# A change to a kernel

A Trainium2 kernel in Tile for eight cores. Each change is traced through the code before it is run; then its result is given, and at the end why.

## The inputs

From the reference program:

~~~python
kernel_name = 'mk_sandwich_d1_jaxref_r8_d74506'
~~~

The reference program's inputs, by name, type and shape, before any split over the cores:

~~~text
L0_attn_x: bfloat16 [16, 256, 128]
L0_attn_w_qkv: bfloat16 [384, 128]
L0_attn_b_qkv: bfloat16 [384]
L0_attn_w_o: bfloat16 [128, 128]
L0_attn_b_o: bfloat16 [128]
L0_ffn_Wqkv: bfloat16 [384, 128]
L0_ffn_bqkv: bfloat16 [384]
L0_ffn_Wo: bfloat16 [128, 128]
L0_ffn_bo: bfloat16 [128]
L0_ffn_g1: bfloat16 [128]
L0_ffn_be1: bfloat16 [128]
L0_ffn_g2: bfloat16 [128]
L0_ffn_be2: bfloat16 [128]
L0_ffn_Wg: bfloat16 [8, 128]
L0_ffn_W1: bfloat16 [8, 128, 512]
L0_ffn_b1: bfloat16 [8, 512]
L0_ffn_W2: bfloat16 [8, 512, 128]
L0_ffn_b2: bfloat16 [8, 128]
~~~

## The kernel

This version passes the check below.

~~~python
from contextlib import ExitStack
import ml_dtypes
import numpy as np
import concourse.bass as bass
import concourse.tile as tile
from concourse import mybir
from concourse.kernels.custom_comms.mesh import tile_mesh_allgather_device, tile_mesh_alltoall_device
F32 = mybir.dt.float32
BF16 = mybir.dt.bfloat16
F16 = mybir.dt.float16
ALU = mybir.AluOpType
AF = mybir.ActivationFunctionType
AX = mybir.AxisListType
EPS = 1e-5
GROUPS = [list(range(8))]
LN_EXP_SET = 6
LEAD = 5
BIG = 1e30
CAP = 80
OVER = 16
NSLOT = 8 * CAP
NONE = 2000.0
def input_shard_spec():
    return {"L0_attn_x": (("core_a", "core_b", "hbm"), None, None)}
def _consts():
    p = np.arange(128)
    eye = np.eye(128)
    pos = p % 8
    bf = np.zeros((128, 7, 128), np.float32)
    bf[:, 0] = eye
    bf[:, 1] = eye - 1.0 / 128
    bf[:, 2] = p[:, None] < p[None, :]
    bf[:, 3] = 1.0
    for r in range(8):
        bf[r, 4] = pos == r
        bf[r, 5] = -1e30 * (pos != r)
    blk = np.zeros((128, 4, CAP), np.float32)
    for c in range(4):
        blk[c, c] = 1.0
    own = np.zeros((128, 128), np.float32)
    for e in range(8):
        own[e, OVER * e : OVER * e + OVER] = 1.0
    for e in range(2):
        bf[e, 6, 64 * e : 64 * e + 64] = 1.0
    base = np.zeros((128, 2, 8), np.float32)
    base[0] = float(CAP) * np.arange(8)
    bf = np.concatenate([bf.reshape(128, -1), base.reshape(128, -1), own, blk.reshape(128, -1)], 1)
    f32 = np.zeros((128, 128 + 4 + 6 + 16), np.float32)
    f32[:, 0:128] = eye - 1.0 / 128
    for k in range(4):
        f32[:, 128 + k] = (p % 32) // 8 == k
        f32[:, 132 + k] = CAP * (2 * k + p // 64) + p % 64
    f32[:, 136] = CAP * (p // OVER) + 64 + p % OVER
    f32[:, 138:154] = np.tile(8.0 - np.arange(8), 2)[None, :]
    h = np.zeros((128, NSLOT + 256), np.float16)
    h[:, :NSLOT] = np.arange(NSLOT)[None, :]
    h[:, NSLOT : NSLOT + 128] = eye
    h[:, NSLOT + 128 :] = 1.0
    return bf.astype(ml_dtypes.bfloat16), f32, h
def kernel(tc: tile.TileContext, ins: dict, outs: list) -> None:
    nc = tc.nc
    out = outs[0]
    x = ins["L0_attn_x"]
    cb_np, cf_np, ch_np = _consts()
    cb_d = nc.inline_tensor(cb_np, name="cb")
    cf_d = nc.inline_tensor(cf_np, name="cf")
    ch_d = nc.inline_tensor(ch_np, name="ch")
    V, A, G, T = nc.vector, nc.scalar, nc.gpsimd, nc.tensor
    with (
        tc.tile_pool(name="const", bufs=1) as cp,
        tc.tile_pool(name="work", bufs=1) as wk,
        tc.tile_pool(name="rot", bufs=3) as rot,
        tc.tile_pool(name="psa", bufs=2, space=bass.MemoryType.PSUM) as psa,
        tc.tile_pool(name="psp", bufs=1, space=bass.MemoryType.PSUM) as psp,
        ExitStack() as st1,
    ):
        A.add_instruction(
            mybir.InstLoadActFuncSet(
                name=nc.get_next_instruction_name(), engine=mybir.EngineType.Activation,
                act_func_set_id=LN_EXP_SET, ins=[], outs=[],
            )
        )
        psb = st1.enter_context(tc.tile_pool(name="psb", bufs=2, space=bass.MemoryType.PSUM))
        def acc(dt=F32, n=512):
            return psa.tile([128, n], dt, name="acc", tag="acc")
        def bank(which, dt=F32, n=512):
            return psp.tile([128, n], dt, name=which, tag=which)
        def wt(shape, dt, name):
            return wk.tile(shape, dt, name=name)
        x0 = wt([128, 4, 128], BF16, "x0")
        nc.sync.dma_start(out=x0[:].rearrange("p b d -> p (b d)"), in_=x[:, :, :].rearrange("s (n b) d -> (s n) (b d)", b=4))
        cb = cp.tile([128, cb_np.shape[1]], BF16, name="cb")
        nc.scalar.dma_start(out=cb[:, 0:256], in_=cb_d[:, 0:256])
        ident, cen, tri, ones_b, mskl, mskr = (cb[:, 128 * k : 128 * k + 128] for k in range(6))
        base16 = cb[:, 896:912]
        own = cb[0:8, 912:1040]
        blk = cb[:, 1040 : 1040 + 4 * CAP]
        blkT = cb[:, 768:896]
        wq1 = cp.tile([128, 3, 128], BF16, name="wq1")
        nc.scalar.dma_start(out=wq1[:], in_=ins["L0_attn_w_qkv"][:, :].rearrange("(t p) d -> p t d", p=128))
        brow = cp.tile([12, 128], BF16, name="brow")
        nc.sync.dma_start(out=brow[0:3, :], in_=ins["L0_attn_b_qkv"][:].rearrange("(t p) -> t p", p=128))
        cf = cp.tile([128, cf_np.shape[1]], F32, name="cf")
        G.dma_start(out=cf[:, 128:], in_=cf_d[:, 128:])
        wo1 = cp.tile([128, 128], BF16, name="wo1")
        nc.scalar.dma_start(out=wo1[:], in_=ins["L0_attn_w_o"][:, :])
        nc.sync.dma_start(out=brow[3:6, :], in_=ins["L0_ffn_bqkv"][:].rearrange("(t p) -> t p", p=128))
        wq2 = cp.tile([128, 3, 128], BF16, name="wq2")
        G.dma_start(out=wq2[:], in_=ins["L0_ffn_Wqkv"][:, :].rearrange("(t p) d -> p t d", p=128))
        wo2 = cp.tile([128, 128], BF16, name="wo2")
        G.dma_start(out=wo2[:], in_=ins["L0_ffn_Wo"][:, :])
        wg = cp.tile([8, 128], BF16, name="wg")
        G.dma_start(out=wg[:], in_=ins["L0_ffn_Wg"][:, :])
        G.dma_start(out=cf[:, 0:128], in_=cf_d[:, 0:128])
        for k, nm in enumerate(("L0_attn_b_o", "L0_ffn_bo", "L0_ffn_g1", "L0_ffn_be1")):
            nc.sync.dma_start(out=brow[6 + k : 7 + k, :], in_=ins[nm][:].unsqueeze(0))
        nc.sync.dma_start(out=cb[:, 256:], in_=cb_d[:, 256:])
        gb = cp.tile([128, 4, 128], BF16, name="gb")
        for k, nm in enumerate(("L0_ffn_g1", "L0_ffn_be1", "L0_ffn_g2", "L0_ffn_be2")):
            nc.sync.dma_start(out=gb[:, k, :], in_=ins[nm][:].partition_broadcast(128))
        ch = cp.tile([128, ch_np.shape[1]], F16, name="ch")
        nc.sync.dma_start(out=ch[:], in_=ch_d[:, :])
        iota, ident16, ones16 = ch[:, 0:NSLOT], ch[:, NSLOT : NSLOT + 128], ch[:, NSLOT + 128 :]
        b1p = cp.tile([128, 8, 128], BF16, name="b1p")
        G.memset(b1p[:], 0.0)
        nc.sync.dma_start(out=b1p[0:4, :, :], in_=ins["L0_ffn_b1"][:, :].rearrange("e (c f) -> c e f", c=4))
        b2p = cp.tile([128, 4, 128], BF16, name="b2p")
        G.memset(b2p[:], 0.0)
        nc.sync.dma_start(out=b2p[0:2, :, :], in_=ins["L0_ffn_b2"][:, :].rearrange("(k e) d -> e k d", e=2))
        b2r = cp.tile([8, 128], BF16, name="b2r")
        nc.sync.dma_start(out=b2r[:], in_=ins["L0_ffn_b2"][:, :])
        w1 = cp.tile([128, 8, 512], BF16, name="w1")
        nc.sync.dma_start(out=w1[:], in_=ins["L0_ffn_W1"][:, :, :].rearrange("e d f -> d e f"))
        w2 = cp.tile([128, 32, 128], BF16, name="w2")
        nc.sync.dma_start(out=w2[:], in_=ins["L0_ffn_W2"][:, :, :].rearrange("e (c p) d -> p (e c) d", p=128))
        epsc = cp.tile([128, 1], F32, name="epsc")
        V.memset(epsc[:], EPS)
        mhalf = cp.tile([128, 2], F32, name="mhalf")
        V.memset(mhalf[:], -0.5)
        def moments(src, n, name):
            st = wt([128, n, 6], F32, name + "_st")
            mv = wt([128, n, 2], F32, name + "_mv")
            for b in range(n):
                V.bn_stats(out=st[:, b, :], in_=src[:, b, :])
            for b in range(n):
                V.bn_aggr(out=mv[:, b, :], in_=st[:, b, :])
            return mv
        def rstd(mv, n, name, between=None):
            ln = wt([128, n], F32, name + "_ln")
            rs = wt([128, n], F32, name + "_rs")
            A.activation(out=ln[:], in_=mv[:, :, 1], func=AF.Ln, bias=epsc[:])
            if between:
                between()
            A.activation(out=rs[:], in_=ln[:], func=AF.Exp, scale=-0.5)
            return rs
        def stats(src, n, name):
            mv = moments(src, n, name)
            return mv, rstd(mv, n, name)
        def norm(eng, dst, src, mv, rs, b):
            eng.tensor_scalar(
                out=dst, in0=src, scalar1=mv[:, b, 0:1], scalar2=rs[:, b : b + 1], op0=ALU.subtract, op1=ALU.mult
            )
        turn = iter(range(100))
        def crit(dt=F32, n=512):
            return bank("po%d" % (next(turn) % 2), dt, n)
        a32 = wt([128, 4, 128], F32, "a32")
        a16 = wt([128, 4, 128], BF16, "a16")
        alo = wt([128, 2, 128], BF16, "alo")
        def cpt(shape, dt, name):
            return cp.tile(shape, dt, name=name)
        bc, bcb = cpt([128, 12], F32, "bc"), cpt([128, 12], BF16, "bcb")
        wo1T, wq2T, wo2T = cpt([128, 128], BF16, "wo1T"), cpt([128, 3, 128], BF16, "wq2T"), cpt([128, 128], BF16, "wo2T")
        wgT, wgp, bo2c = cpt([128, 8], BF16, "wgT"), cpt([128, 8], F32, "wgp"), cpt([128, 1], F32, "bo2c")
        bo1b = cpt([128, 128], F32, "bo1b")
        bo1p, bo2p = cpt([128, 128], BF16, "bo1p"), cpt([128, 128], BF16, "bo2p")
        gch, gcl, goh, gol = (cpt([128, 8], BF16, n) for n in ("gch", "gcl", "goh", "gol"))
        colb, lc = cpt([128, 2, 128], BF16, "colb"), cpt([128, 8], F32, "lc")
        G.memset(bo1p[:], 0.0)
        G.memset(bo2p[:], 0.0)
        def prep():
            pb = acc(BF16, 1024)
            T.transpose(pb[:, 0:12], brow[:], ident[0:12, 0:12])
            pw = acc()
            T.matmul(pw[:, 0:128], lhsT=wo1[:], rhs=cen, start=True, stop=True)
            A.copy(out=bc[:, 0:10], in_=pb[:, 0:10])
            A.copy(out=bcb[:, 0:10], in_=pb[:, 0:10])
            A.copy(out=wo1T[:], in_=pw[:, 0:128])
            yield
            pw = acc()
            T.matmul(pw[0:1, 0:128], lhsT=bcb[:, 2:3], rhs=wo1T[:], start=True, stop=False)
            T.matmul(pw[0:1, 0:128], lhsT=bcb[:, 6:7], rhs=cen, start=False, stop=True)
            V.tensor_copy(out=bo1p[0:1, :], in_=pw[0:1, 0:128])
            yield
            pw = acc()
            T.matmul(pw[:, 0:128], lhsT=ones_b, rhs=bo1p[:], start=True, stop=True)
            V.tensor_copy(out=bo1b[:], in_=pw[:, 0:128])
            yield
            pt = acc(BF16, 1024)
            for t in range(3):
                T.transpose(pt[:, 128 * t : 128 * t + 128], wq2[:, t, :], ident)
            V.tensor_copy(out=wq2T[:].rearrange("p t e -> p (t e)"), in_=pt[:, 0:384])
            yield
            pb = acc(BF16, 1024)
            T.transpose(pb[:, 0:128], wo2[:], ident)
            T.transpose(pb[:, 128:136], wg[:], ident[0:8, 0:8])
            V.tensor_copy(out=wo2T[:], in_=pb[:, 0:128])
            V.tensor_copy(out=wgT[:], in_=pb[:, 128:136])
            V.tensor_scalar(out=wgp[:], in0=pb[:, 128:136], scalar1=bc[:, 8:9], scalar2=None, op0=ALU.mult)
            V.tensor_copy(out=colb[:, 1, :], in_=bc[:, 9:10].to_broadcast([128, 128]))
            yield
            pw = acc()
            T.matmul(pw[:, 0:8], lhsT=cf[:, 0:128], rhs=wgp[:], start=True, stop=True)
            V.tensor_copy(out=gch[:], in_=pw[:, 0:8])
            V.tensor_tensor(out=gcl[:], in0=pw[:, 0:8], in1=gch[:], op=ALU.subtract)
            yield
            pw = acc()
            T.matmul(pw[0:1, 0:128], lhsT=bcb[:, 5:6], rhs=wo2T[:], start=True, stop=False)
            T.matmul(pw[0:1, 0:128], lhsT=bcb[:, 7:8], rhs=ident, start=False, stop=True)
            V.tensor_copy(out=bo2p[0:1, :], in_=pw[0:1, 0:128])
            yield
            pw = acc()
            T.matmul(pw[:, 0:1], lhsT=wo2T[:], rhs=bcb[:, 5:6], start=True, stop=True)
            V.tensor_tensor(out=bo2c[:], in0=pw[:, 0:1], in1=bc[:, 7:8], op=ALU.add)
            V.tensor_copy(out=colb[:, 0, :], in_=bo2c[:].to_broadcast([128, 128]))
            yield
            pw = acc()
            T.matmul(pw[:, 0:8], lhsT=wo2[:], rhs=gch[:], start=True, stop=False)
            T.matmul(pw[:, 0:8], lhsT=wo2[:], rhs=gcl[:], start=False, stop=True)
            V.tensor_copy(out=goh[:], in_=pw[:, 0:8])
            V.tensor_tensor(out=gol[:], in0=pw[:, 0:8], in1=goh[:], op=ALU.subtract)
            yield
            pw = acc()
            T.matmul(pw[:, 0:8], lhsT=colb[:, 1, :], rhs=wgT[:], start=True, stop=True)
            V.tensor_copy(out=lc[:], in_=pw[:, 0:8])
            yield
        kT = wt([128, 512], BF16, "kT")
        qb = wt([128, 512], BF16, "qb")
        q4 = wt([128, 4, 512], BF16, "q4")
        vA = wt([128, 4, 16, 9], BF16, "vA")
        G.memset(vA[:, :, :, 8:9], 1.0)
        aT3 = wt([128, 2, 4, 64], BF16, "aT")
        aT = aT3[:].rearrange("p s b t -> p (s b t)")
        wq1T = cp.tile([128, 3, 128], BF16, name="wq1T")
        bc1 = cp.tile([128, 3], F32, name="bc1")
        pieces = prep()
        pqk = {}
        def masked_q(cs):
            for k in range(4):
                V.tensor_scalar(out=q4[:, k, cs], in0=qb[:, cs], scalar1=cf[:, 128 + k : 129 + k], scalar2=None, op0=ALU.mult)
        def qk(s, pq, pk):
            cs = slice(256 * s, 256 * s + 256)
            T.matmul(pq[:, 0:256], lhsT=wq1T[:, 0, :], rhs=aT[:, cs], start=True, stop=True)
            T.matmul(pk[:, 0:256], lhsT=wq1T[:, 1, :], rhs=aT[:, cs], start=True, stop=True)
            A.activation(out=kT[:, cs], in_=pk[:, 0:256], func=AF.Identity, bias=bc1[:, 1:2])
            V.tensor_scalar(out=qb[:, cs], in0=pq[:, 0:256], scalar1=bc1[:, 0:1], scalar2=None, op0=ALU.add)
        def values(s):
            pv = acc()
            for m in range(2):
                t = 2 * s + m
                T.matmul(pv[:, 128 * m : 128 * m + 128], lhsT=aT[:, 128 * t : 128 * t + 128], rhs=wq1T[:, 2, :], start=True, stop=True)
            V.tensor_copy(out=vA[:, 2 * s : 2 * s + 2, :, 0:8], in_=pv[:, 0:256].rearrange("p (t h c) -> p t h c", t=2, h=16))
        def setup():
            pt = crit(BF16, 1024)
            for t in range(3):
                T.transpose(pt[:, 128 * t : 128 * t + 128], wq1[:, t, :], ident)
            mv, rs = stats(x0, 4, "ln0")
            A.copy(out=wq1T[:].rearrange("p t e -> p (t e)"), in_=pt[:, 0:384])
            pb = acc(BF16, 1024)
            T.transpose(pb[:, 0:3], brow[0:3, :], ident[0:3, 0:3])
            A.copy(out=bc1[:], in_=pb[:, 0:3])
            for b in range(4):
                norm(V, a16[:, b, :], x0[:, b, :], mv, rs, b)
            pt = crit(BF16, 1024)
            for b in range(4):
                T.transpose(pt[:, 128 * b : 128 * b + 128], a16[:, b, :], ident)
            for s in range(2):
                (V.tensor_copy if s == 0 else A.copy)(
                    out=aT3[:, s], in_=pt[:, 0:512].rearrange("p (b s n) -> p s b n", b=4, s=2)[:, s],
                )
            next(pieces)
            big = [psb.tile([128, 1024], F32, name="pqk", tag="big") for _ in range(2)]
            qk(0, big[0], big[1])
            masked_q(slice(0, 128))
            qk(1, crit(), crit())
            values(0)
            scores(0)
            scores(1)
            next(pieces)
            masked_q(slice(256, 384))
            values(1)
            return mv, rs
        SC1 = float(1.0 / np.sqrt(np.float32(128)))
        SC2 = float(1.0 / np.sqrt(32.0))
        sct = {}
        steps = [(s, ip, m) for s in range(2) for ip in range(2) for m in range(2)]
        def scores(n):
            g, (s, ip, m) = n // 8, steps[n % 8]
            sc = sct[n] = psb.tile([128, 1024], F32, name="sc", tag="big")
            for i2 in range(2):
                i = 2 * ip + i2
                T.matmul(
                    sc[:, 512 * i2 : 512 * i2 + 512].rearrange("p (j l) -> p j l", j=4),
                    lhsT=kT[32 * i : 32 * i + 32, 256 * s + 128 * m : 256 * s + 128 * m + 128],
                    rhs=q4[32 * i : 32 * i + 32, :, 256 * s + 128 * g : 256 * s + 128 * g + 128],
                    start=True, stop=True, tile_position=(32 * i, 0),
                )
        hTs, pos = {}, {}
        rng = wt([128, 82], F32, "rng")
        rc1, rc2, cmr = rng[:, 0:64], rng[:, 64:80], wt([128, 2], F32, "cmr")
        def heads(g, s):
            po = pos.pop((g, s))
            pov = po[:, 0:144].rearrange("p (h c) -> p h c", h=16)
            rc = rc1[:, 32 * g + 16 * s : 32 * g + 16 * s + 16]
            V.reciprocal(out=rc, in_=pov[:, :, 8])
            hd = wt([128, 16, 8], BF16, "hd%d%d" % (g, s))
            V.tensor_tensor(out=hd[:], in0=pov[:, :, 0:8], in1=rc.unsqueeze(2).to_broadcast([128, 16, 8]), op=ALU.mult)
            return hd
        def turn_heads(g, s, hd):
            pt = acc(BF16, 1024)
            T.transpose(pt[:, 0:128], hd[:].rearrange("p h c -> p (h c)"), ident)
            (A.copy if (g, s) == (1, 1) else V.tensor_copy)(
                out=hTs[g][:].rearrange("p (b s n) -> p s b n", b=2, s=2)[:, s],
                in_=pt[:, 0:128].rearrange("p (b n) -> p b n", b=2),
            )
        def step(n, before=()):
            g, (s, ip, m) = n // 8, steps[n % 8]
            if n % 8 == 0:
                hTs[g] = wt([128, 256], BF16, "hT%d" % g)
            if (ip, m) == (0, 0):
                pos[g, s] = bank("po%d" % s)
            e = rot.tile([128, 8, 128], BF16, name="ex", tag="ex")
            A.activation(out=e[:].rearrange("p j l -> p (j l)"), in_=sct.pop(n)[:], func=AF.Exp, scale=SC1)
            if n + 2 < 16:
                scores(n + 2)
            for f in before:
                f()
            pov = pos[g, s][:, 0:144].rearrange("p (h c) -> p h c", h=16)
            for ij in range(8):
                h = 8 * ip + ij
                T.matmul(
                    pov[:, h, :], lhsT=e[:, ij, :], rhs=vA[:, 2 * s + m, h, :],
                    start=(ip == 0 and m == 0 and ij == 0), stop=(m == 1), skip_group_check=True,
                )
        prs, x1ss, lns = {}, {}, {}
        def residual(part):
            if part == 0:
                prs[1] = bank("po0")
            kw = dict(start=part == 0, stop=False, skip_group_check=True)
            prv = prs[1][:, 0:256].rearrange("p (b d) -> p b d", b=2)
            if part == 0:
                T.matmul(prv, lhsT=ident, rhs=a16[:, 2:4, :], **kw)
            elif part == 1:
                T.matmul(prv, lhsT=ident, rhs=alo[:], **kw)
            else:
                T.matmul(prv, lhsT=ones_b, rhs=bo1p[:].unsqueeze(1).to_broadcast([128, 2, 128]), **kw)
        def project(g):
            if g == 0:
                prs[0] = acc()
            prv = prs[g][:, 0:256].rearrange("p (b d) -> p b d", b=2)
            for b in range(2):
                T.matmul(
                    prv[:, b, :], lhsT=hTs[g][:, 128 * b : 128 * b + 128], rhs=wo1T[:],
                    start=(g == 0), stop=True, skip_group_check=True,
                )
            if g == 0:
                r1 = wt([128, 2, 128], F32, "r1")
                V.tensor_tensor(out=r1[:], in0=prv, in1=a32[:, 0:2, :], op=ALU.add)
                prv = r1
            prs[g] = prv
            lns[g] = moments(prv, 2, "ln1%d" % g)
        def finish1(g, rs):
            x1s = x1ss[g] = wt([128, 2, 128], F32, "x1s%d" % g)
            for b in range(2):
                V.scalar_tensor_tensor(
                    out=x1s[:, b, :], in0=prs[g][:, b, :], scalar=rs[:, b : b + 1], in1=x0[:, 2 * g + b, :], op0=ALU.mult, op1=ALU.add
                )
        def exchange(g, x1s):
            x1 = wt([128, 2, 128], F32, "x1%d" % g)
            tile_mesh_alltoall_device(
                tc, x1[:].rearrange("p b d -> p (b d)"), x1s[:].rearrange("p b d -> p (b d)"),
                pattern="R (s a S) f -> S (R s a) f", sizes={"S": 8, "R": 8, "s": 2, "a": 8}, replica_groups=GROUPS,
            )
            return x1
        g1b, be1b, g2b, be2b = (gb[:, k, :] for k in range(4))
        q2s, v2s = [], []
        for g in range(2):
            q2 = wt([128, 4, 256], BF16, "q2%d" % g)
            G.memset(q2[:], 0.0)
            v2 = wt([128, 2, 4, 33], BF16, "v2%d" % g)
            G.memset(v2[:, :, :, 32:33], 1.0)
            q2s.append(q2)
            v2s.append(v2)
        def gather(g, fin):
            al = wt([128, 8, 256], BF16, "al%d" % g)
            tile_mesh_allgather_device(tc, al[:], fin[:], "R p f -> S p R f", replica_groups=GROUPS)
            ov = out[:, :, :].rearrange("s (a R g b) d -> g (s a) R (b d)", R=8, a=8, g=2)[g]
            for k in range(2):
                (nc.sync, nc.gpsimd if g == 0 else nc.scalar)[k].dma_start(out=ov[:, 4 * k : 4 * k + 4], in_=al[:, 4 * k : 4 * k + 4, :])
        good = wt([128, 2, 82], BF16, "good")
        every = wt([128, 8, 4], BF16, "every")
        def in_range():
            G.tensor_scalar(out=rng[:, 80:82], in0=cmr[:], scalar1=BIG / (CAP + 0.5), scalar2=None, op0=ALU.mult)
            G.tensor_scalar(out=good[:, 0, :], in0=rng[:], scalar1=1.0 / BIG, scalar2=None, op0=ALU.is_ge)
            G.tensor_scalar(out=good[:, 1, :], in0=rng[:], scalar1=BIG, scalar2=None, op0=ALU.is_le)
            G.tensor_tensor(out=good[:, 0, :], in0=good[:, 0, :], in1=good[:, 1, :], op=ALU.mult)
        def verdict(pf):
            low, mine = wt([128, 1], F32, "low"), wt([128, 4], BF16, "mine")
            T.matmul(pf[:, 0:82], lhsT=ones_b, rhs=good[:, 0, :], start=True, stop=True)
            V.tensor_reduce(out=low[:], in_=pf[:, 0:82], axis=AX.X, op=ALU.min)
            V.tensor_scalar(out=mine[:], in0=low[:].to_broadcast([128, 4]), scalar1=127.5, scalar2=None, op0=ALU.is_lt)
            tile_mesh_allgather_device(tc, every[:], mine[:], "R p f -> S p R f", replica_groups=GROUPS)
        def softmax_rows(sc, scale):
            n = sc.shape[1] // 128
            mx = rot.tile([128, 1], F32, name="smx", tag="smx")
            V.tensor_reduce(out=mx[:], in_=sc, axis=AX.X, op=ALU.max)
            V.tensor_scalar(out=mx[:], in0=mx[:], scalar1=-scale, scalar2=None, op0=ALU.mult)
            e = rot.tile([128, 256], BF16, name="sme", tag="sme")
            A.activation(out=e[:, 0 : 128 * n], in_=sc, func=AF.Exp, scale=scale, bias=mx[:])
            pt = acc(BF16, 1024)
            for k in range(n):
                T.transpose(pt[:, 128 * k : 128 * k + 128], e[:, 128 * k : 128 * k + 128], ident)
            eT = rot.tile([128, 2, 128], BF16, name="smT", tag="smT")
            V.tensor_copy(out=eT[:, 0:n, :], in_=pt[:, 0 : 128 * n].rearrange("p (n q) -> p n q", n=n))
            return eT
        def safe_attention1(g, s):
            po = pos[g, s] = bank("po%d" % s)
            pov = po[:, 0:144].rearrange("p (h c) -> p h c", h=16)
            for h in range(16):
                r = slice(32 * (h // 4), 32 * (h // 4) + 32)
                sc = psc[0].tile([128, 512], F32, name="cc", tag="cc")
                T.matmul(
                    sc[:, 0:256], lhsT=q4[r, h % 4, 256 * s + 128 * g : 256 * s + 128 * g + 128], rhs=kT[r, 256 * s : 256 * s + 256],
                    start=True, stop=True, tile_position=(32 * (h // 4), 0),
                )
                eT = softmax_rows(sc[:, 0:256], SC1)
                for m in range(2):
                    T.matmul(
                        pov[:, h, :], lhsT=eT[:, m, :], rhs=vA[:, 2 * s + m, h, :],
                        start=(h == 0 and m == 0), stop=(m == 1), skip_group_check=True,
                    )
        def layer2(g, x1s_all, safe=False):
            N = lambda nm: "%s%d" % (nm, g)
            def bk(tag, dt=F32, n=512):
                if g == 1:
                    return psc[0].tile([128, n], dt, name="cc", tag="cc")
                return acc(dt, n) if tag == "acc" else bank(tag, dt, n)
            ev = A.copy
            x1 = x1s_all[g]
            mv = moments(x1, 2, N("ln2"))
            yield
            rs = rstd(mv, 2, N("ln2"))
            yield
            c16 = wt([128, 2, 128], BF16, N("c16"))
            c32 = wt([128, 2, 128], F32, N("c32"))
            clo = wt([128, 2, 128], BF16, N("clo"))
            for b in range(2):
                norm(V, c16[:, b, :], x1[:, b, :], mv, rs, b)
            for b in range(2):
                norm(G, c32[:, b, :], x1[:, b, :], mv, rs, b)
                G.tensor_tensor(out=clo[:, b, :], in0=c32[:, b, :], in1=c16[:, b, :], op=ALU.subtract)
            pt = bk("acc", BF16, 1024)
            for b in range(2):
                T.transpose(pt[:, 128 * b : 128 * b + 128], c16[:, b, :], ident)
            scs = []
            def mask():
                sc = bk("acc")
                scs.append(sc)
                scv = sc[:].rearrange("p (h q) -> p h q", h=4)
                T.matmul(scv, lhsT=mskl, rhs=mskr.unsqueeze(1).to_broadcast([128, 4, 128]), start=True, stop=False)
            if not safe:
                mask()
            yield
            cT = wt([128, 256], BF16, N("cT"))
            ev(out=cT[:], in_=pt[:, 0:256])
            yield
            pq = bk("po0")
            T.matmul(pq[:, 0:256], lhsT=wq2T[:, 0, :], rhs=cT[:], start=True, stop=True)
            pk = bk("po1")
            T.matmul(pk[:, 0:256], lhsT=wq2T[:, 1, :], rhs=cT[:], start=True, stop=True)
            for b in range(2):
                T.matmul(
                    pq[:, 256 + 128 * b : 384 + 128 * b], lhsT=cT[:, 128 * b : 128 * b + 128], rhs=wq2T[:, 2, :], start=True, stop=True
                )
            if not safe:
                mask()
            yield
            q2, v2 = q2s[g], v2s[g]
            k2 = wt([128, 256], BF16, N("k2"))
            A.activation(out=k2[:], in_=pk[:, 0:256], func=AF.Identity, bias=bc[:, 4:5])
            for h in range(4):
                ps = slice(32 * h, 32 * h + 32)
                if h >= 2:
                    A.activation(out=q2[ps, h, :], in_=pq[ps, 0:256], func=AF.Identity, bias=bc[ps, 3:4])
                else:
                    V.tensor_scalar(out=q2[ps, h, :], in0=pq[ps, 0:256], scalar1=bc[ps, 3:4], scalar2=None, op0=ALU.add)
            yield
            V.tensor_copy(out=v2[:, :, :, 0:32], in_=pq[:, 256:512].rearrange("p (t h c) -> p t h c", t=2, h=4))
            yield
            po = bk("po1")
            pov = po[:, 0:264].rearrange("p (b h c) -> p b h c", b=2, h=4)
            h2 = wt([128, 2, 128], BF16, N("h2"))
            if safe:
                for b in range(2):
                    bs = slice(128 * b, 128 * b + 128)
                    for h in range(4):
                        sc = bk("acc")
                        T.matmul(sc[:, 0:128], lhsT=mskr, rhs=mskl, start=True, stop=False)
                        T.matmul(sc[:, 0:128], lhsT=q2[:, h, bs], rhs=k2[:, bs], start=False, stop=True)
                        eT = softmax_rows(sc[:, 0:128], SC2)
                        T.matmul(
                            pov[:, b, h, :], lhsT=eT[:, 0, :], rhs=v2[:, b, h, :],
                            start=(b == 0 and h == 0), stop=True, skip_group_check=True,
                        )
            for b in range(0 if safe else 2):
                scv = scs[b][:].rearrange("p (h q) -> p h q", h=4)
                T.matmul(scv, lhsT=k2[:, 128 * b : 128 * b + 128], rhs=q2[:, :, 128 * b : 128 * b + 128], start=False, stop=True)
            yield
            for b in range(0 if safe else 2):
                e = rot.tile([128, 4, 128], BF16, name="e2", tag="e2")
                A.activation(out=e[:].rearrange("p h q -> p (h q)"), in_=scs[b][:], func=AF.Exp, scale=SC2)
                for h in range(4):
                    T.matmul(
                        pov[:, b, h, :], lhsT=e[:, h, :], rhs=v2[:, b, h, :],
                        start=(b == 0 and h == 0), stop=True, skip_group_check=True,
                    )
            yield
            rc = rc2[:, 8 * g : 8 * g + 8].rearrange("p (b h) -> p b h", b=2)
            V.reciprocal(out=rc, in_=pov[:, :, :, 32])
            V.tensor_tensor(
                out=h2[:].rearrange("p b (h c) -> p b h c", h=4), in0=pov[:, :, :, 0:32],
                in1=rc.unsqueeze(3).to_broadcast([128, 2, 4, 32]), op=ALU.mult,
            )
            pt = bk("acc", BF16, 1024)
            for b in range(2):
                T.transpose(pt[:, 128 * b : 128 * b + 128], clo[:, b, :], ident)
            cTl = wt([128, 256], BF16, N("cTl"))
            ev(out=cTl[:], in_=pt[:, 0:256])
            yield
            pr = bk("po0")
            prv = pr[:, 0:256].rearrange("p (b d) -> p b d", b=2)
            for b in range(2):
                T.matmul(prv[:, b, :], lhsT=ident, rhs=c16[:, b, :], start=(b == 0), stop=False, skip_group_check=True)
                T.matmul(prv[:, b, :], lhsT=ident, rhs=clo[:, b, :], start=False, stop=False, skip_group_check=True)
                T.matmul(prv[:, b, :], lhsT=ones_b, rhs=bo2p[:], start=False, stop=False, skip_group_check=True)
            h2T = wt([128, 2, 128], BF16, N("h2T"))
            pt = bk("acc", BF16, 1024)
            for b in range(2):
                T.transpose(pt[:, 128 * b : 128 * b + 128], h2[:, b, :], ident)
            ev(out=h2T[:].rearrange("p b d -> p (b d)"), in_=pt[:, 0:256])
            yield
            for b in range(2):
                T.matmul(prv[:, b, :], lhsT=h2T[:, b, :], rhs=wo2T[:], start=False, stop=True, skip_group_check=True)
            pg = bk("po1")
            pgv = pg[:, 0:16].rearrange("p (b e) -> p b e", b=2)
            for b in range(2):
                bs = slice(128 * b, 128 * b + 128)
                kw = dict(skip_group_check=True)
                T.matmul(pgv[:, b, :], lhsT=cT[:, bs], rhs=gch[:], start=(b == 0), stop=False, **kw)
                T.matmul(pgv[:, b, :], lhsT=cT[:, bs], rhs=gcl[:], start=False, stop=False, **kw)
                T.matmul(pgv[:, b, :], lhsT=cTl[:, bs], rhs=gch[:], start=False, stop=False, **kw)
                T.matmul(pgv[:, b, :], lhsT=colb[:, 0, :], rhs=gch[:], start=False, stop=False, **kw)
                T.matmul(pgv[:, b, :], lhsT=h2T[:, b, :], rhs=goh[:], start=False, stop=False, **kw)
                T.matmul(pgv[:, b, :], lhsT=h2T[:, b, :], rhs=gol[:], start=False, stop=True, **kw)
            yield
            mv = moments(prv, 2, N("ln3"))
            yield
            rs = rstd(mv, 2, N("ln3"))
            y16 = wt([128, 2, 128], BF16, N("y16"))
            n32, nb = wt([128, 2, 128], F32, N("n32")), wt([128, 2], F32, N("nb"))
            G.tensor_tensor(out=nb[:], in0=mv[:, :, 0], in1=rs[:], op=ALU.mult)
            G.tensor_scalar(out=nb[:], in0=nb[:], scalar1=-1.0, scalar2=None, op0=ALU.mult)
            for b in range(2):
                A.activation(out=n32[:, b, :], in_=prv[:, b, :], func=AF.Identity, scale=rs[:, b : b + 1], bias=nb[:, b : b + 1])
            for t, op in ((g1b, ALU.mult), (be1b, ALU.add)):
                G.tensor_tensor(
                    out=(n32 if op == ALU.mult else y16)[:], in0=n32[:], in1=t.unsqueeze(1).to_broadcast([128, 2, 128]), op=op,
                )
            yield
            lg = wt([128, 2, 8], F32, N("lg"))
            mx = wt([128, 2], F32, N("mx"))
            mi = wt([128, 2], F32, N("mi"))
            oh = wt([128, 2, 8], BF16, N("oh"))
            sl = wt([128, 2, 8], F32, N("sl"))
            slot = wt([128, 2], F32, N("slot"))
            rank8 = cf[:, 138:154].rearrange("p (b e) -> p b e", b=2)
            bc8 = lambda t: t[:].unsqueeze(2).to_broadcast([128, 2, 8])
            for b in range(2):
                V.scalar_tensor_tensor(out=lg[:, b, :], in0=pgv[:, b, :], scalar=rs[:, b : b + 1], in1=lc[:], op0=ALU.mult, op1=ALU.add)
            V.tensor_reduce(out=mx[:], in_=lg[:], axis=AX.X, op=ALU.max)
            for b in range(2):
                V.scalar_tensor_tensor(out=lg[:, b, :], in0=lg[:, b, :], scalar=mx[:, b : b + 1], in1=rank8[:, b, :], op0=ALU.is_ge, op1=ALU.mult)
            yield
            V.tensor_reduce(out=mi[:], in_=lg[:], axis=AX.X, op=ALU.max)
            V.tensor_tensor(out=oh[:], in0=rank8, in1=bc8(mi), op=ALU.is_equal)
            yield
            pp = bk("po1")
            ppv = pp[:, 0:16].rearrange("p (b e) -> p b e", b=2)
            T.matmul(pp[:, 0:16], lhsT=ones_b, rhs=base16, start=True, stop=False, skip_group_check=True)
            T.matmul(pp[:, 0:16], lhsT=tri, rhs=oh[:].rearrange("p b e -> p (b e)"), start=False, stop=False, skip_group_check=True)
            T.matmul(ppv[:, 1, :], lhsT=ones_b, rhs=oh[:, 0, :], start=False, stop=True, skip_group_check=True)
            for b in range(2):
                T.matmul(pp[:, 16:24], lhsT=ones_b, rhs=oh[:, b, :], start=False, stop=(b == 1), skip_group_check=True)
            if safe:
                T.matmul(pp[:, 32:48], lhsT=tri, rhs=oh[:].rearrange("p b e -> p (b e)"), start=False, stop=False, skip_group_check=True)
                T.matmul(pp[:, 40:48], lhsT=ones_b, rhs=oh[:, 0, :], start=False, stop=True, skip_group_check=True)
                place = wt([128, 2], F32, N("place"))
                V.tensor_tensor(out=sl[:], in0=pp[:, 32:48].rearrange("p (b e) -> p b e", b=2), in1=oh[:], op=ALU.mult)
                V.tensor_reduce(out=place[:], in_=sl[:], axis=AX.X, op=ALU.add)
            yield
            V.tensor_tensor(out=sl[:], in0=ppv, in1=oh[:], op=ALU.mult)
            V.tensor_reduce(out=slot[:], in_=sl[:], axis=AX.X, op=ALU.add)
            if not safe:
                V.tensor_reduce(out=cmr[:, g : g + 1], in_=pp[:, 16:24], axis=AX.X, op=ALU.max)
                if g == 1:
                    in_range()
            for rnd in range(4 if safe else 1):
                sr = slot
                if safe:
                    sr, ok = wt([128, 2], F32, N("sr")), wt([128, 2], F32, N("ok"))
                    V.tensor_scalar(out=ok[:], in0=place[:], scalar1=float(CAP * rnd), scalar2=None, op0=ALU.is_ge)
                    V.tensor_scalar(out=sr[:], in0=place[:], scalar1=float(CAP * rnd + CAP), scalar2=None, op0=ALU.is_lt)
                    V.tensor_tensor(out=ok[:], in0=ok[:], in1=sr[:], op=ALU.mult)
                    V.tensor_scalar(out=sr[:], in0=slot[:], scalar1=float(-CAP * rnd) - NONE, scalar2=None, op0=ALU.add)
                    V.tensor_tensor(out=sr[:], in0=sr[:], in1=ok[:], op=ALU.mult)
                    V.tensor_scalar(out=sr[:], in0=sr[:], scalar1=NONE, scalar2=None, op0=ALU.add)
                D = wt([128, 2, NSLOT], BF16, N("D"))
                dg = wt([128, 2, 128], F16, N("dg"))
                for b in range(2):
                    V.tensor_scalar(out=D[:, b, :], in0=iota, scalar1=sr[:, b : b + 1], scalar2=None, op0=ALU.is_equal)
                for b in range(2):
                    G.tensor_scalar(out=dg[:, b, :], in0=ident16, scalar1=sr[:, b : b + 1], scalar2=None, op0=ALU.mult)
                yield
                xd = wt([128, NSLOT], BF16, N("xd"))
                pds = [bk("acc"), bk("acc")]
                for j in range(2):
                    for b in range(2):
                        T.matmul(
                            pds[j][:, 0 : 4 * CAP], lhsT=y16[:, b, :], rhs=D[:, b, 4 * CAP * j : 4 * CAP * j + 4 * CAP],
                            start=(b == 0), stop=(b == 1),
                        )
                ps = bk("po1")
                T.matmul(ps[:, 0:256], lhsT=ones16, rhs=dg[:].rearrange("p b t -> p (b t)"), start=True, stop=True)
                yield
                for j in range(2):
                    A.copy(out=xd[:, 4 * CAP * j : 4 * CAP * j + 4 * CAP], in_=pds[j][:, 0 : 4 * CAP])
                yield
                slb = wt([128, 256], F16, N("slb"))
                A.copy(out=slb[:], in_=ps[:, 0:256])
                osb = wt([128, 5, 128], BF16, N("osb"))
                if rnd == 0:
                    pm = bk("po0")
                    pmv = pm[:, 0:256].rearrange("p (b d) -> p b d", b=2)
                    for b in range(2):
                        T.matmul(pmv[:, b, :], lhsT=ident, rhs=y16[:, b, :], start=(b == 0), stop=False, skip_group_check=True)
                over = psc[0].tile([128, 512], F32, name="cc", tag="cc") if safe else pm
                povT, pov = over[:, 256:384], over[:, 384:512]
                T.matmul(povT, lhsT=b2r[:], rhs=own, start=safe, stop=False, skip_group_check=True)
                ovs = wt([128, 128], BF16, N("ovs"))
                hes = {}
                def up(k):
                    he = hes[k] = rot.tile([128, 2, 4, CAP], BF16, name="he", tag="he")
                    for e2 in range(2):
                        e = 2 * k + e2
                        ph = bk("acc")
                        T.matmul(ph[:, 0 : 4 * CAP], lhsT=b1p[:, e, :], rhs=blk, start=True, stop=False, skip_group_check=True)
                        for c in range(4):
                            T.matmul(
                                ph[:, CAP * c : CAP * c + CAP], lhsT=w1[:, e, 128 * c : 128 * c + 128],
                                rhs=xd[:, CAP * e : CAP * e + CAP], start=False, stop=(c == 3), skip_group_check=True,
                            )
                        A.activation(out=he[:, e2, :, :].rearrange("p c t -> p (c t)"), in_=ph[:, 0 : 4 * CAP], func=AF.Relu)
                def down_over(k):
                    for e2 in range(2):
                        e = 2 * k + e2
                        for c in range(4):
                            T.matmul(
                                povT[:, OVER * e : OVER * e + OVER], lhsT=w2[:, 4 * e + c, :], rhs=hes[k][:, e2, c, 64:CAP],
                                start=False, stop=(c == 3), skip_group_check=True,
                            )
                def down(k):
                    po = bk("po1")
                    T.matmul(po[:, 0:128], lhsT=blkT, rhs=b2p[:, k, :], start=True, stop=False, skip_group_check=True)
                    for c in range(4):
                        for e2 in range(2):
                            T.matmul(
                                po[64 * e2 : 64 * e2 + 64, 0:128], lhsT=hes[k][:, e2, c, 0:64], rhs=w2[:, 4 * (2 * k + e2) + c, :],
                                start=False, stop=(c == 3), tile_position=(0, 64 * e2), skip_group_check=True,
                            )
                    A.copy(out=osb[:, k, :], in_=po[:, 0:128])
                def combine(k):
                    for b in range(2):
                        T.matmul(
                            pmv[:, b, :], lhsT=DT[:, k, 128 * b : 128 * b + 128], rhs=osb[:, k, :],
                            start=False, stop=(k == 4), skip_group_check=True,
                        )
                yield
                up(0)
                up(1)
                yield
                DT = wt([128, 5, 256], BF16, N("DT"))
                for k in range(5):
                    V.tensor_scalar(out=DT[:, k, :], in0=slb[:], scalar1=cf[:, 132 + k : 133 + k], scalar2=None, op0=ALU.is_equal)
                for k in range(4):
                    down_over(k)
                    if k == 3:
                        V.tensor_copy(out=ovs[:], in_=povT)
                    down(k)
                    if k + 2 < 4:
                        up(k + 2)
                    yield
                    if k == 1 and g == 1 and not safe:
                        verdict(bk("acc"))
                    if k:
                        combine(k - 1)
                T.matmul(pov, lhsT=ovs[:], rhs=ident, start=False, stop=True, skip_group_check=True)
                A.copy(out=osb[:, 4, :], in_=pov)
                yield
                combine(3)
                combine(4)
                yield
                z = wt([128, 2, 128], F32, N("z"))
            mv = moments(pmv, 2, N("ln4"))
            yield
            rs = rstd(mv, 2, N("ln4"))
            z4 = wt([128, 2, 128], F32, N("z4"))
            for b in range(2):
                V.scalar_tensor_tensor(out=z[:, b, :], in0=pmv[:, b, :], scalar=mv[:, b, 0:1], in1=g2b, op0=ALU.subtract, op1=ALU.mult)
            yield
            for b in range(2):
                V.scalar_tensor_tensor(out=z4[:, b, :], in0=z[:, b, :], scalar=rs[:, b : b + 1], in1=be2b, op0=ALU.mult, op1=ALU.add)
            mv = moments(z4, 2, N("ln5"))
            yield
            rs = rstd(mv, 2, N("ln5"))
            for b in range(2):
                V.tensor_scalar(out=z4[:, b, :], in0=z4[:, b, :], scalar1=mv[:, b, 0:1], scalar2=None, op0=ALU.subtract)
            yield
            fin = wt([128, 256], BF16, N("fin"))
            for b in range(2):
                V.scalar_tensor_tensor(
                    out=fin[:, 128 * b : 128 * b + 128], in0=z4[:, b, :], scalar=rs[:, b : b + 1], in1=x1[:, b, :], op0=ALU.mult, op1=ALU.add
                )
            gather(g, fin)
        x1 = [None, None]
        psc = []
        gens = [layer2(0, x1), layer2(1, x1)]
        ET = mybir.EngineType
        with tc.manual_schedule(engines={ET.PE, ET.Activation, ET.DVE}):
            mv, rs = setup()
            hd = {}
            posts = {
                4: lambda: turn_heads(0, 0, hd[0]),
                8: lambda: turn_heads(0, 1, hd[1]),
                9: lambda: project(0),
                12: lambda: turn_heads(1, 0, hd[2]),
            }
            piece = lambda: next(pieces, None)
            idle = {
                9: (piece,), 12: (piece,), 13: (piece,),
                14: (lambda: residual(0), lambda: residual(1), piece),
                15: (lambda: residual(2), piece),
            }
            for n in range(16):
                step(n, idle.get(n, ()))
                if n in posts:
                    posts[n]()
                if n % 4 == 3:
                    hd[n // 4] = heads(n // 8, n // 4 % 2)
                if n < 2:
                    masked_q(slice(256 * n + 128, 256 * n + 256))
                if n < 3:
                    next(pieces, None)
                if n == 0:
                    for b in range(4):
                        norm(G, a32[:, b, :], x0[:, b, :], mv, rs, b)
                        if b < 2:
                            G.tensor_tensor(out=a32[:, b, :], in0=a32[:, b, :], in1=bo1b[:], op=ALU.add)
                        else:
                            G.tensor_tensor(out=alo[:, b - 2, :], in0=a32[:, b, :], in1=a16[:, b, :], op=ALU.subtract)
                if n == 11:
                    rs0 = wt([128, 2], F32, "ln10_rs")
                    G.tensor_scalar(out=rs0[:], in0=lns[0][:, :, 1], scalar1=EPS, scalar2=None, op0=ALU.add)
                    G.tensor_tensor(out=rs0[:], in0=rs0[:], in1=mhalf[:], op=ALU.pow)
                    finish1(0, rs0)
                    x1[0] = exchange(0, x1ss[0])
            turn_heads(1, 1, hd[3])
            project(1)
            next(gens[0])
            rs1 = rstd(lns[1], 2, "ln11")
            next(gens[0])
            finish1(1, rs1)
            x1[1] = exchange(1, x1ss[1])
            next(gens[0])
            next(gens[0])
        with tc.manual_schedule(engines={ET.PE, ET.DVE}):
            st1.close()
            psc.append(st1.enter_context(tc.tile_pool(name="psc", bufs=4, space=bass.MemoryType.PSUM)))
            for _ in range(LEAD - 4):
                next(gens[0], None)
            while gens:
                for t in list(gens):
                    try:
                        next(t)
                    except StopIteration:
                        gens.remove(t)
        fi = wt([1, 1], mybir.dt.int32, "fi")
        V.tensor_reduce(out=fi[:], in_=every[0:1, :, 0], axis=AX.X, op=ALU.max)
        bad = nc.values_load(fi[0:1, 0:1], min_val=0, max_val=128)
        with tc.If(bad > 0, preferred_fallthrough_block=False):
            for g in range(2):
                hTs[g] = wt([128, 256], BF16, "hT%d" % g)
                for s in range(2):
                    safe_attention1(g, s)
                    turn_heads(g, s, heads(g, s))
                if g == 1:
                    for part in range(3):
                        residual(part)
                project(g)
                finish1(g, rstd(lns[g], 2, "ln1%d" % g))
                x1[g] = exchange(g, x1ss[g])
            for g in range(2):
                for _ in layer2(g, x1, safe=True):
                    pass
~~~

## The check

Each version is built for the chip and then run in the instruction-level simulator with its race detector on. The run must end, and the outputs must be finite and agree with the reference within bounds. A version can fail by a data race, a semaphore race, a deadlock, NaN or inf, wrong values, a read of memory that it has not written, or a refusal by the build. The simulator fills memory that was never written with NaN and refuses most reads of bytes that still belong to an earlier tile. Tile gives a tile its slot at its first write; tiles of one tag take their slots in the order in which the code first writes them, while other ready work may be reordered; a deadlock over slots is found when the kernel is built. The race detector takes semaphore waits and drains, with what follows from them, as order. Queue order serves between TensorE's matmuls and transposes, except in the row-tile case below; on another engine it does not order a compute instruction's write after an earlier compute instruction's read, whatever the distance. It also counts as data races, when nothing orders them, two engines on one PSUM bank and 32-partition quadrant, reads included; two matmuls from different row tiles of one tiling mode into one bank and quadrant; and two Pool instructions in which different Q7 cores both read or both write the same 16 partitions, the cores being counted from each operand's start partition. A wait on an engine's compute instruction covers its earlier compute instructions. Most reads of SBUF or PSUM bytes last written under another tensor's name are refused, padding included.

## Change 1, to the kernel above

~~~diff
--- before.py
+++ after.py
@@ -17,6 +17,7 @@
 LEAD = 5
 BIG = 1e30
 CAP = 80
+TOP = (1, 3, 5, 7)
 OVER = 16
 NSLOT = 8 * CAP
 NONE = 2000.0
@@ -26,7 +27,7 @@
     p = np.arange(128)
     eye = np.eye(128)
     pos = p % 8
-    bf = np.zeros((128, 7, 128), np.float32)
+    bf = np.zeros((128, 6, 128), np.float32)
     bf[:, 0] = eye
     bf[:, 1] = eye - 1.0 / 128
     bf[:, 2] = p[:, None] < p[None, :]
@@ -37,14 +38,13 @@
     blk = np.zeros((128, 4, CAP), np.float32)
     for c in range(4):
         blk[c, c] = 1.0
-    own = np.zeros((128, 128), np.float32)
+    own, sel = np.zeros((128, 128), np.float32), np.zeros((128, 4, 128), np.float32)
     for e in range(8):
         own[e, OVER * e : OVER * e + OVER] = 1.0
-    for e in range(2):
-        bf[e, 6, 64 * e : 64 * e + 64] = 1.0
+        sel[e, e // 2, 64 * (e % 2) : 64 * (e % 2) + 64] = 1.0
     base = np.zeros((128, 2, 8), np.float32)
     base[0] = float(CAP) * np.arange(8)
-    bf = np.concatenate([bf.reshape(128, -1), base.reshape(128, -1), own, blk.reshape(128, -1)], 1)
+    bf = np.concatenate([bf.reshape(128, -1), base.reshape(128, -1), own, blk.reshape(128, -1), sel.reshape(128, -1)], 1)
     f32 = np.zeros((128, 128 + 4 + 6 + 16), np.float32)
     f32[:, 0:128] = eye - 1.0 / 128
     for k in range(4):
@@ -92,10 +92,10 @@
         cb = cp.tile([128, cb_np.shape[1]], BF16, name="cb")
         nc.scalar.dma_start(out=cb[:, 0:256], in_=cb_d[:, 0:256])
         ident, cen, tri, ones_b, mskl, mskr = (cb[:, 128 * k : 128 * k + 128] for k in range(6))
-        base16 = cb[:, 896:912]
-        own = cb[0:8, 912:1040]
-        blk = cb[:, 1040 : 1040 + 4 * CAP]
-        blkT = cb[:, 768:896]
+        base16 = cb[:, 768:784]
+        own = cb[0:8, 784:912]
+        blk = cb[:, 912 : 912 + 4 * CAP]
+        sel = cb[0:8, 912 + 4 * CAP :].rearrange("p (k t) -> p k t", k=4)
         wq1 = cp.tile([128, 3, 128], BF16, name="wq1")
         nc.scalar.dma_start(out=wq1[:], in_=ins["L0_attn_w_qkv"][:, :].rearrange("(t p) d -> p t d", p=128))
         brow = cp.tile([12, 128], BF16, name="brow")
@@ -124,9 +124,8 @@
         b1p = cp.tile([128, 8, 128], BF16, name="b1p")
         G.memset(b1p[:], 0.0)
         nc.sync.dma_start(out=b1p[0:4, :, :], in_=ins["L0_ffn_b1"][:, :].rearrange("e (c f) -> c e f", c=4))
-        b2p = cp.tile([128, 4, 128], BF16, name="b2p")
-        G.memset(b2p[:], 0.0)
-        nc.sync.dma_start(out=b2p[0:2, :, :], in_=ins["L0_ffn_b2"][:, :].rearrange("(k e) d -> e k d", e=2))
+        b1w = cp.tile([32, 128], BF16, name="b1w")
+        nc.sync.dma_start(out=b1w[:], in_=ins["L0_ffn_b1"][:, :].rearrange("e (c f) -> (e c) f", c=4))
         b2r = cp.tile([8, 128], BF16, name="b2r")
         nc.sync.dma_start(out=b2r[:], in_=ins["L0_ffn_b2"][:, :])
         w1 = cp.tile([128, 8, 512], BF16, name="w1")
@@ -175,8 +174,12 @@
         bo1p, bo2p = cpt([128, 128], BF16, "bo1p"), cpt([128, 128], BF16, "bo2p")
         gch, gcl, goh, gol = (cpt([128, 8], BF16, n) for n in ("gch", "gcl", "goh", "gol"))
         colb, lc = cpt([128, 2, 128], BF16, "colb"), cpt([128, 8], F32, "lc")
+        b1c, nb1, b2f = cpt([128, 32], BF16, "b1c"), cpt([128, 32], BF16, "nb1"), cpt([8, 128], BF16, "b2f")
+        bwh, bwl = cpt([128, 8], BF16, "bwh"), cpt([128, 8], BF16, "bwl")
         G.memset(bo1p[:], 0.0)
         G.memset(bo2p[:], 0.0)
+        G.memset(bwh[:], 0.0)
+        G.memset(bwl[:], 0.0)
         def prep():
             pb = acc(BF16, 1024)
             T.transpose(pb[:, 0:12], brow[:], ident[0:12, 0:12])
@@ -232,6 +235,27 @@
             pw = acc()
             T.matmul(pw[:, 0:8], lhsT=colb[:, 1, :], rhs=wgT[:], start=True, stop=True)
             V.tensor_copy(out=lc[:], in_=pw[:, 0:8])
+            yield
+            pb = acc(BF16, 1024)
+            T.transpose(pb[:, 0:32], b1w[:], ident[0:32, 0:32])
+            A.copy(out=b1c[:], in_=pb[:, 0:32])
+            A.mul(out=nb1[:], in_=pb[:, 0:32], mul=-1.0)
+            yield
+            pw = acc()
+            for e in TOP:
+                for c in range(4):
+                    T.matmul(
+                        pw[:, e : e + 1], lhsT=w2[:, 4 * e + c, :], rhs=b1c[:, 4 * e + c : 4 * e + c + 1],
+                        start=(e == TOP[0] and c == 0), stop=(c == 3), skip_group_check=True,
+                    )
+            A.copy(out=bwh[:, 1:8:2], in_=pw[:, 1:8:2])
+            V.tensor_tensor(out=bwl[:, 1:8:2], in0=pw[:, 1:8:2], in1=bwh[:, 1:8:2], op=ALU.subtract)
+            yield
+            pw = acc()
+            T.matmul(pw[0:8, 0:128], lhsT=bwh[:], rhs=ident, start=True, stop=False)
+            T.matmul(pw[0:8, 0:128], lhsT=bwl[:], rhs=ident, start=False, stop=False)
+            T.matmul(pw[0:8, 0:128], lhsT=ident[0:8, 0:8], rhs=b2r[:], start=False, stop=True)
+            A.copy(out=b2f[:], in_=pw[0:8, 0:128])
             yield
         kT = wt([128, 512], BF16, "kT")
         qb = wt([128, 512], BF16, "qb")
@@ -654,7 +678,7 @@
                         T.matmul(pmv[:, b, :], lhsT=ident, rhs=y16[:, b, :], start=(b == 0), stop=False, skip_group_check=True)
                 over = psc[0].tile([128, 512], F32, name="cc", tag="cc") if safe else pm
                 povT, pov = over[:, 256:384], over[:, 384:512]
-                T.matmul(povT, lhsT=b2r[:], rhs=own, start=safe, stop=False, skip_group_check=True)
+                T.matmul(povT, lhsT=b2f[:], rhs=own, start=safe, stop=False, skip_group_check=True)
                 ovs = wt([128, 128], BF16, N("ovs"))
                 hes = {}
                 def up(k):
@@ -662,13 +686,20 @@
                     for e2 in range(2):
                         e = 2 * k + e2
                         ph = bk("acc")
-                        T.matmul(ph[:, 0 : 4 * CAP], lhsT=b1p[:, e, :], rhs=blk, start=True, stop=False, skip_group_check=True)
+                        if e not in TOP:
+                            T.matmul(ph[:, 0 : 4 * CAP], lhsT=b1p[:, e, :], rhs=blk, start=True, stop=False, skip_group_check=True)
                         for c in range(4):
                             T.matmul(
                                 ph[:, CAP * c : CAP * c + CAP], lhsT=w1[:, e, 128 * c : 128 * c + 128],
-                                rhs=xd[:, CAP * e : CAP * e + CAP], start=False, stop=(c == 3), skip_group_check=True,
+                                rhs=xd[:, CAP * e : CAP * e + CAP], start=(e in TOP and c == 0), stop=(c == 3), skip_group_check=True,
                             )
-                        A.activation(out=he[:, e2, :, :].rearrange("p c t -> p (c t)"), in_=ph[:, 0 : 4 * CAP], func=AF.Relu)
+                        if e in TOP:
+                            V.tensor_tensor(
+                                out=he[:, e2, :, :], in0=ph[:, 0 : 4 * CAP].rearrange("p (c t) -> p c t", c=4),
+                                in1=nb1[:, 4 * e : 4 * e + 4].unsqueeze(2).to_broadcast([128, 4, CAP]), op=ALU.max,
+                            )
+                        else:
+                            A.activation(out=he[:, e2, :, :].rearrange("p c t -> p (c t)"), in_=ph[:, 0 : 4 * CAP], func=AF.Relu)
                 def down_over(k):
                     for e2 in range(2):
                         e = 2 * k + e2
@@ -679,7 +710,7 @@
                             )
                 def down(k):
                     po = bk("po1")
-                    T.matmul(po[:, 0:128], lhsT=blkT, rhs=b2p[:, k, :], start=True, stop=False, skip_group_check=True)
+                    T.matmul(po[:, 0:128], lhsT=sel[:, k, :], rhs=b2f[:], start=True, stop=False, skip_group_check=True)
                     for c in range(4):
                         for e2 in range(2):
                             T.matmul(
@@ -755,7 +786,7 @@
             }
             piece = lambda: next(pieces, None)
             idle = {
-                9: (piece,), 12: (piece,), 13: (piece,),
+                9: (piece,), 10: (piece,), 11: (piece,), 12: (piece,), 13: (piece,),
                 14: (lambda: residual(0), lambda: residual(1), piece),
                 15: (lambda: residual(2), piece),
             }
@@ -789,6 +820,8 @@
             next(gens[0])
             finish1(1, rs1)
             x1[1] = exchange(1, x1ss[1])
+            for _ in pieces:
+                pass
             next(gens[0])
             next(gens[0])
         with tc.manual_schedule(engines={ET.PE, ET.DVE}):
~~~

### Trace

**Step 1. Hunks in order.**
- `TOP = (1, 3, 5, 7)` is a module constant naming four experts.
- `_consts`: `bf` drops from 7 to 6 blocks. `sel` (128, 4, 128) replaces the old block 6 and is appended last.
- `cb` views: `base16`, `own` and `blk` move 128 columns down, and `sel` is new.
- `b2p` and its memset go. `b1w` [32, 128] arrives on the sync queue.
- New tiles `b1c`, `nb1`, `b2f`, `bwh`, `bwl`, with Pool memsets of the last two.
- `prep`: three more pieces, tag `acc`, PE, ACT and DVE.
- `povT` is seeded from `b2f`.
- `up`: TOP experts lose the bias matmul, and DVE `max` replaces the ACT Relu.
- `down`: the seed is `sel` times `b2f`.
- `idle` gains entries 10 and 11, and a drain loop over `pieces` follows `exchange(1, ...)`.

**Step 2. Constant offsets.** The columns are 6*128 = 768, then base 16 (to 784), own 128 (to 912), blk 320 (to 1232) and sel 512 (to 1744). The views are `cb[:, 768:784]`, `cb[0:8, 784:912]`, `cb[:, 912 : 912 + 4 * CAP]` and `cb[0:8, 912 + 4 * CAP :]`, the last 512 wide and split k=4 by t=128. All match. The six-way unpack still ends at `mskr`, 640..768. `nc.sync.dma_start(out=cb[:, 256:], ...)` fills every moved column.

**Step 3. Algebra of the bias.** relu(h+b) = max(h, -b) + b, so the second layer is W2ᵀmax(h,-b) + W2ᵀb + b2. Does `b2f` hold the last two terms?
- `b1w` row 4e+c holds b1[e, 128c:128c+128], so after the transpose `b1c[p, 4e+c]` is that unit.
- `w2` is `"e (c p) d -> p (e c) d"`, so `w2[:, 4e+c, :]` has the same p.
- `pw[:, e]` sums c = 0..3 and gives W2ᵀb over d. For e=1 these are columns 4..7, and for e=7 columns 28..31.
- `bwh` transposed through `ident` gives [8, 128], `bwl` adds the residue, and `ident[0:8, 0:8]` times `b2r` adds b2.

Even rows stay at b2 because columns 0, 2, 4, 6 of `bwh` and `bwl` are memset to zero, and even experts keep their own bias matmul. The algebra holds.

**Step 4. `sel` against the old seed.** Row t of `po` gets the sum over e of `sel[e, k, t]*b2f[e]`. For k=0, t<64 takes e=0 and t≥64 takes e=1; for k=3 these are 6 and 7. This agrees with `po[64 * e2 : ...]`. The overflow block uses `own[e, 16e:16e+16]` with `b2f`, so both places that consume `he` for a TOP expert receive the correction, and each exactly once.

**Step 5. Written bits in `ph`.** Without the bias matmul, only columns 0..79 are named by the matmul with `start=(e in TOP and c == 0)`. Are columns 80..319 then added to stale data? The Trainium skill's PSUM page says a first matmul clears the bits over the whole 2 KiB bank in the quadrants written. M is 128, so all four quadrants are clear, and c=1, 2, 3 find clear bits and overwrite. Each column range receives one matmul. PE order is code order under `manual_schedule(engines={ET.PE, ET.DVE})`. In the `If` branch PE is not listed, yet the four matmuls depend on the same `w1`, `xd` and slot, and `safe_attention1` has the same start-once shape. No printed line gives c=1 an earlier readiness than c=0.

**Step 6. Written bits in `pw` of piece 12.** e=1, c=0 starts the bank. c=1..3 accumulate in column 1. e=3, c=0 meets a clear bit and overwrites, then accumulates; the trip for e=7 is alike. Only `pw[:, 1:8:2]` is read, columns 1, 3, 5, 7, so unwritten PSUM stays unread.

**Step 7. Count of pieces.** `prep` had 10 yields and now has 13. Calls: `setup` two (1, 2), n=0..2 three (3, 4, 5), idle 9..13 five (6..10), idle 14 and 15 (11, 12), and the drain loop runs 13. `bo1b` is still piece 3, emitted at n=0 before `norm(G, a32...)`. `lc` is piece 10 at n=13, ahead of layer 2. `nb1` comes at n=14 and `b2f` in the drain, both before any `up`. Writers therefore precede readers in code.

**Step 8. Slots of `acc` (2 banks) in the first block.** Each new piece opens one tile whose readers are issued in the same piece: 11 by two ACT reads, 12 by an ACT copy then DVE, 13 by `A.copy(out=b2f...)`. Could the drain sit inside a stretch where layer 2 holds both banks? `gens[0]` opens its `pt` and its first `mask()` on its third `next`. The drain stands between the second and the third, so neither is open. `project(0)` empties its `prv` into `r1` at n=9, before step 10. Every wait points backward in code.

**Step 9. Stall on `w2`.** Piece 12 makes PE wait for the `w2` load at n=15. That DMA depends on nothing computed, so this costs time only.

**Step 10. Deadlock in the second block.** DVE is now in order and drains odd `ph` tiles. For g=0, e=2 and e=3 can take the banks that ACT frees from e=0 and that `max` of e=1 frees, an earlier DVE instruction. That `max` waits on earlier PE matmuls, and `nb1` was written earlier, in piece 11. For g=1, four `cc` slots hold `pm` and rotate three, with the same direction. Tag `he` has 3 slots: `up(3)` needs `he` 0, released by `down(0)`, which is earlier. Generator 0 leads by five steps, so when generator 1 reaches `up(0)`, generator 0 is past its k=3 down. No cycle forms.

**Step 11. Operand rules.** `max` reads one PSUM input (`ph`) and one SBUF input (`nb1` broadcast [128, 4, 80]), and writes bf16 to SBUF, so the one-PSUM-input limit holds. Pool touches only SBUF in its memsets. `A.mul(..., mul=-1.0)` is an ACT multiply by a constant; its keyword name is not visible in the printed lines, though the operation exists. The `sel` matmul has K=8, M=128, like the `b2r`/`own` matmul. Its row tile starts at row 0, and the tiled ones that follow in `down` use K=128, so inside `down` no two different row tiles of one mode meet.

**Step 12. PSUM sharing.** In piece 12 ACT and DVE read one bank, but the DVE subtract needs `bwh`, which the ACT copy writes, so a wait separates them. ACT and DVE drain different `ph` tiles, which lie in different banks while both are live. Their `he` writes fall in disjoint halves, and the `down` matmuls need both.

**Step 13. Precision.** `-b` is exact in bf16. `b2f` is rounded once, and `max(h, -b)` rounds like the old Relu output. The check's bounds are not printed. The error is of bf16 size and reaches a bf16 `osb` anyway; routing is computed earlier and is untouched.

**Step 14. Weighing.** No fault was found. The riskiest new access is `ph` columns 80..319 without a covering start, closed by the c == 0 start clearing the whole bank. Residual doubts are the added rounding and the `If` branch's free order. The forecast is a pass.

Verdict before the run: it passes the check (chance of passing: 86 in 100).

### Result

The version passed the check.

## Why change 1 passed

A near version deadlocked:

~~~text
concourse.bass_interp.DeadlockException: Deadlock detected!
Tile acc_647 (needed by I-648, InstMatmult from kernel.py::240) is waiting for a slot of tag 'acc' (without tag= or offset=, a tile's tag is its name) of pool 'psa' (bufs=2); all of that tag's slots are held by acc_642, acc_645.
If the tiles on a line above must be live at the same time, raise bufs= for their tag or give some of them another tag.
Core 0, ins I-649, InstTensorCopy from kernel.py::241 deadlocked waiting for instruction I-648, InstMatmult from kernel.py::240 to complete in instruction I-649
[cut]
~~~

From that version to this one:

~~~diff
--- before.py
+++ after.py
@@ -787,5 +787,5 @@
             piece = lambda: next(pieces, None)
             idle = {
-                9: (piece,), 12: (piece,), 13: (piece,),
+                9: (piece,), 10: (piece,), 11: (piece,), 12: (piece,), 13: (piece,),
                 14: (lambda: residual(0), lambda: residual(1), piece),
                 15: (lambda: residual(2), piece),
@@ -821,7 +821,7 @@
             finish1(1, rs1)
             x1[1] = exchange(1, x1ss[1])
-            next(gens[0])
             for _ in pieces:
                 pass
+            next(gens[0])
             next(gens[0])
         with tc.manual_schedule(engines={ET.PE, ET.DVE}):
~~~

The place where the near version broke was the order of slots of tag `acc` in pool `psa` (bufs=2) at the end of the first schedule block. The third `next(gens[0])` opens `pt = bk("acc", BF16, 1024)` and then `mask()` opens another `acc` tile. Both stay live past its `yield`: `pt` until `ev(out=cT[:], ...)` in the fourth `next`, the mask tile until its Exp much later.

The near version drained `pieces` after that third call. By then 10 pieces had run (2 in `setup`, 3 at n=0..2, 3 at 9, 12 and 13, 2 at 14 and 15). Piece 11 therefore asked for a third slot. Counted from the diff's hunk header, the code lines in the message are its `T.transpose(pb[:, 0:32], b1w[:], ...)` and `A.copy(out=b1c[:], ...)`. The message says acc_647 waits while acc_642 and acc_645 hold both slots. These are `pt` and the mask tile: the numbers between them leave room for the two transposes into `pt` (643, 644) and the one mask matmul (646), which are the instructions the code issues just before piece 11. The block keeps PE and Activation in code order, so the freeing `ev` copy stands behind the waiting `A.copy`.

The rule, from the message and this order: a third live tile cannot enter a two-slot tag. Draining before the third `next(gens[0])` meets it. The entries `10: (piece,), 11: (piece,)` leave only piece 13 to drain. Those entries with the old drain place would likely still jam on piece 13 (not run).

On a chip. No chip run of this version is shown, and a pass in the simulator leaves that open.

The trace in hindsight. The forecast was right. Step 8 decided it: it asked whether the drain sits where layer 2 holds both banks, and closed that with "The drain stands between the second and the third, so neither is open". The near run shows that question was a real risk, though step 14 named the `ph` columns as the riskiest new access. The recount agrees: 13 pieces, 12 called by n=15, one drained; constants end at column 1744; generator 0 leads by five. The result settles the doubt of step 13 about rounding for these inputs, and the slot order of step 10 as built. Step 5 rested partly on a guess about the PE order in the `If` branch, where PE is not listed; whether that branch ran is not shown. Step 11 took the keyword `mul=` unseen; the build accepted it.

To carry over. When extra work is interleaved into a generator schedule that keeps engines in code order, list which tiles of the shared tag stay live across the `yield` at each insertion point. Confirm that a slot is free there, or is freed by an instruction issued earlier.
